# A change to a kernel

A Trainium2 kernel in raw Bass. Each change is traced through the code before it is run; then its result is given, and at the end why.

## The inputs

From the reference program:

~~~python
kernel_name = 'mk_gnn_resnorm_d2_gnn_r64_06a3cc'
~~~

The reference program's inputs, by name, type and shape:

~~~text
x: float32 [100000, 128]
src: int32 [25000]
dst: int32 [25000]
L0_gnn_W_msg: float32 [256, 128]
L0_gnn_b_msg: float32 [128]
L0_gnn_W_upd: float32 [256, 128]
L0_gnn_b_upd: float32 [128]
L1_gnn_W: float32 [128, 128]
L1_gnn_att_src: float32 [1, 4, 32]
L1_gnn_att_dst: float32 [1, 4, 32]
~~~

## The kernel

This version passes the check below. Parts that the changes do not touch are left out, as marked.

~~~python
from contextlib import ExitStack
import numpy as np
import concourse.bass as bass
from concourse import mybir
F32, BF16, F16, I32 = mybir.dt.float32, mybir.dt.bfloat16, mybir.dt.float16, mybir.dt.int32
ALU = mybir.AluOpType
ACT = mybir.ActivationFunctionType
AX = mybir.AxisListType
P = 128
EPS = 1e-5
ROOT_EPS = EPS ** 0.5
SLOPE = 0.2
BIG = 1e30
# ... lines 14 to 20 stand in the diff
SOFT_EXP = 18
# ... lines 22 to 28 stand in the diff
    E = src.shape[0]
    H, HD = att_src.shape[1], att_src.shape[2]
    T = -(-E // P)
    ST = 4
    NV = T // ST
    J = 4
    GROUP = P * J
# ... lines 36 to 42 stand in the diff
    D0 = C0 + NV + len(C_MORE)
    D_DENSE = NG - D0
    assert D_DENSE < NV
    assert D == P and T == NV * ST and N == FULL * GROUP + TAIL * J and NG == 4 * NV
# ... lines 47 to 57 stand in the diff
    x_main = x[0:FULL * GROUP, :].rearrange("(n p j) d -> n p (j d)", p=P, j=J)
    x_tail = x[FULL * GROUP:N, :].rearrange("(p j) d -> p (j d)", j=J)
    out_main = out[0:FULL * GROUP, :].rearrange("(n p j) d -> n p (j d)", p=P, j=J)
    out_tail = out[FULL * GROUP:N, :].rearrange("(p j) d -> p (j d)", j=J)
    with ExitStack() as ctx:
        def sb(name, shape, dt=F32):
            return ctx.enter_context(nc.sbuf_tensor(name, shape, dt))
        def sem(name):
            return ctx.enter_context(nc.semaphore(name))
        def sems(name, n):
            return [sem(f"{name}{k}") for k in range(n)]
        bank = ctx.enter_context(nc.psum_tensor("bank", [P, 8, 512], F32))
        rows = sb("rows", [P, T, D])
        src_i = sb("src_i", [P, T], I32)
        q_i = sb("q_i", [P, T], I32)
        place, counted, code, miss = sb("place", [P, 16]), sb("counted", [P, 16]), sb("code", [P, 8]), sb("miss", [P, 8])
        late_i, groups_due = sb("late_i", [P, LT], I32), sb("groups_due", [P, 1], I32)
        due = sb("due", [P, 1], I32)
        due_f = sb("due_f", [P, 1])
        next_first = sb("next_first", [P, 1], I32)
        same = sb("same", [P, T])
        is_last = sb("is_last", [P, T])
        not_last = sb("not_last", [P, T])
        in_first = sb("in_first", [P, T])
        in_tail = sb("in_tail", [P, T])
        dst_inner = sb("dst_inner", [P, T], I32)
        first_end = sb("first_end", [P, T])
        first_at = sb("first_at", [P, 1], I32)
        first_write = sb("first_write", [P, 1], I32)
        first_base = sb("first_base", [P, 1], I32)
        first_n = sb("first_n", [P, 2])
        first_w = sb("first_w", [P, H])
# ... lines 90 to 94 left out
        look = sb("look", [P, 2, T + 1], F16)
        first_half = sb("first_half", [P, 1])
        ends = sb("ends", [P, 2])
# ... lines 98 to 103 stand in the diff
        keys16 = hA.rearrange("p h t -> p (h t)")[:, 0:T].bitcast(F16)
        diff16 = hA.rearrange("p h t -> p (h t)")[:, T:T + P // 2].bitcast(F16)
        src_b2 = hB.rearrange("p h t -> p (h t)")[:, 0:4 * P].rearrange("p (k c) -> p k c", k=2)
        ge = hB.rearrange("p h t -> p (h t)")[:, 4 * P:6 * P].bitcast(F16).rearrange("p (k c) -> p k c", k=2)
# ... lines 108 to 112 left out
        ident = sb("ident", [P, P])
# ... lines 114 to 149 left out
        first_x1, first_h, first_sum, first_out = [y_e[:, 1, k * D:(k + 1) * D] for k in range(4)]
        first_self = x1_t[:, 0:D]
# ... lines 152 to 158 left out
        part = y_e[:, 0, :]
# ... lines 160 to 164 left out
        src_loaded, dst_loaded, w_loaded = sem("src_loaded"), sem("dst_loaded"), sem("w_loaded")
        att_loaded = sem("att_loaded")
        pool_const = sem("pool_const")
        keys_made, look_pe, look_ready, src_cols_saved = sem("keys_made"), sem("look_pe"), sem("look_ready"), sem("src_cols_saved")
        src_b_landed, ge_made, look_made, found = sems("src_b_landed", 4), sem("ge_made"), sem("look_made"), sem("found")
        code_made, q_made_rows = sem("code_made"), sem("q_made_rows")
        masks_made, masks_chain = sem("masks_made"), sem("masks_chain")
        setup_dve, setup_pe, weights_ready = sem("setup_dve"), sem("setup_pe"), sem("weights_ready")
        x_loaded, out_stored = sems("x_loaded", 4), sems("out_stored", 4)
        xt_made, xt_ready, yz_made = sem("xt_made"), sem("xt_ready"), sem("yz_made")
        stats_done, q_made, s_made, out_ready = sem("stats_done"), sem("q_made"), sem("s_made"), sem("out_ready")
        root_done, ms_made, root_o_done = sem("root_done"), sem("ms_made"), sem("root_o_done")
        src_landed, src_saved, scanned = sems("src_landed", 4), sems("src_saved", 2), sem("scanned")
        a1_made, at_ready, a2_made, ysrc_made = sem("a1_made"), sem("at_ready"), sem("a2_made"), sem("ysrc_made")
        carry_made, carry_ready, carry_done = sem("carry_made"), sem("carry_ready"), sem("carry_done")
        dst_landed = sems("dst_landed", 4)
        sums_made, e1_made, et_ready, e2_made = sem("sums_made"), sem("e1_made"), sem("et_ready"), sem("e2_made")
        delta_made, y_made, sq_done, r_made = sem("delta_made"), sem("y_made"), sem("sq_done"), sem("r_made")
        x1_made, e3_made, x1t_ready, e4_made = sem("x1_made"), sem("e3_made"), sem("x1t_ready"), sem("e4_made")
        a_kept = sem("a_kept")
        y_stored, node_stored = sems("y_stored", 2), sems("node_stored", 2)
        h_kept, h_stored = sem("h_kept"), sem("h_stored")
        late_idx_saved, late_idx_loaded = sem("late_idx_saved"), sem("late_idx_loaded")
        late_saved, late_loaded, late_scattered = sem("late_saved"), sem("late_loaded"), sem("late_scattered")
        due_made, h_loaded, first_h_landed, tail_carried = (sem("due_made"), sems("h_loaded", 4), sem("first_h_landed"),
                                                            sem("tail_carried"))
        ys_loaded, ds_landed = sems("ys_loaded", 4), sems("ds_landed", 4)
        sq2_done, c3_made, yt_ready, c4_made = sem("sq2_done"), sem("c3_made"), sem("yt_ready"), sem("c4_made")
        r2_made, h2_made = sem("r2_made"), sem("h2_made")
        alpha_made, soft_dve, soft_pe, soft_act = sem("alpha_made"), sem("soft_dve"), sem("soft_pe"), sem("soft_act")
        weighted, summed = sem("weighted"), sem("summed")
        sums_stored = sems("sums_stored", 4)
        first_x1_landed, first_sum_landed = sem("first_x1_landed"), sem("first_sum_landed")
        first_self_made, first_total, first_chain = sem("first_self_made"), sem("first_total"), sem("first_chain")
        first_root_done, first_fin, first_scattered = sem("first_root_done"), sem("first_fin"), sem("first_scattered")
        node_loaded = sems("node_loaded", 4)
# ... lines 201 to 206 stand in the diff
        def atleast(eng, s, value):
            if not isinstance(value, int) or value > 0:
# ... lines 209 to 219 left out
        def c_groups(v):
            g = C0 + v + sum(w < v for w in C_MORE)
            return [group(g + k) for k in range(2 if v in C_MORE else 1)]
# ... lines 223 to 228 stand in the diff
            return group(D0 + v - 1) if 0 < v <= D_DENSE else None
        def over_d_steps(step):
# ... lines 231 to 233 left out
            return v if v < 2 else 1 + v // 2
        def steps_of(b):
# ... lines 236 to 241 stand in the diff
            n, u, k = g
            return (n - 1, u - 1, 3) if k == 0 else (n - 1, u, k - 1)
        def parts_of(g):
            return TAIL if isinstance(g[0], int) and g[0] == NG - 1 else P
# ... lines 246 to 249 left out
        def src_buf(u):
            k = u % 4
# ... lines 252 to 257 stand in the diff
            return table[:, bass.ds(v * ST * D, ST * D)]
        LAST_C = group(D0 - 1)
        block = ctx.enter_context(nc.Block())
        @block.sync
        def _(sp):
# ... lines 263 to 267 left out
            sp.dma_start(b_rows, b_upd.rearrange("(a d) -> a d", a=1).to_broadcast([P, D])).then_inc(w_loaded, 16)
            sp.dma_start(bm_row, b_msg.rearrange("(a d) -> a d", a=1).to_broadcast([P, D])).then_inc(w_loaded, 16)
# ... lines 270 to 293 left out
            def store_out(g):
                n, u, k = g
                sp.wait_ge(out_ready, 2 * n + 2)
                if isinstance(n, int) and n == NG - 1:
                    sp.dma_start(out_tail, out_st[0:TAIL, k, :]).then_inc(out_stored[k], 16)
                elif isinstance(n, int):
                    sp.dma_start(out_main[n], out_st[:, k, :]).then_inc(out_stored[k], 16)
                else:
                    sp.dma_start(out_main[bass.ds(n, 1)].rearrange("a p f -> (a p) f"), out_st[:, k, :]
                                 ).then_inc(out_stored[k], 16)
            def ahead(g, by=3):
                n, u, k = g
                if isinstance(n, int) and n + by >= NG:
# ... lines 307 to 313 left out
            def load_src(u):
                atleast(sp, ge_made, u - 3)
                if u == 0:
                    sp.wait_ge(src_cols_saved, 32)
                sp.dma_start(src_buf(u), src_cols[2 * u:2 * u + 2, :].rearrange("(a t) p -> a (t p)", a=1
                                                                                ).to_broadcast([P, 2 * P])
                             ).then_inc(src_b_landed[u % 4], 16)
            def step_a(v, i, s, g, first):
                if v == 4:
# ... lines 323 to 329 stand in the diff
                sp.wait_ge(ysrc_made, v + 1)
                sp.dma_start(step_cols(src_rows, v), y_src[:, s % 2, :]).then_inc(src_saved[s % 2], 16)
# ... lines 332 to 339 stand in the diff
                sp.dma_start(node_rows[:, bass.ds(v * ST * D, ST * D)], node[:, s % 2, :]).then_inc(node_stored[s % 2], 16)
            def store_y(v, s):
                sp.wait_ge(y_made, v + 1)
                sp.dma_start(y_rows[:, bass.ds(v * ST * D, ST * D)], y_e[:, s % 2, :]).then_inc(y_stored[s % 2], 16)
            def store_h(v):
                sp.wait_ge(h_kept, v + 1)
                sp.dma_start(step_cols(h_rows, v), h_st).then_inc(h_stored, 16)
            def step_b(v, i, s, gs, first):
                for g in gs:
# ... lines 349 to 351 left out
                if not first:
# ... lines 353 to 358 left out
            def load_ys(v):
                atleast(sp, c3_made, v - 3)
                atleast(sp, sq2_done, v - 3)
                sp.dma_start(ring[:, v % 4, :], src_rows[:, bass.ds(v * ST * D, ST * D)]).then_inc(ys_loaded[v % 4], 16)
# ... lines 363 to 365 left out
            for v in range(4):
                load_ys(v)
# ... lines 368 to 379 stand in the diff
                    dense(g)
            over_c_steps(step_c)
# ... lines 382 to 387 left out
            def load_d(v):
                atleast(sp, total_made, v - 3)
                sp.dma_start(ring[:, v % 4, :], step_cols(node_rows, v)).then_inc(node_loaded[v % 4], 16)
                atleast(sp, parts_made, v - 3)
                sp.dma_start(h_buf(v), step_cols(h_rows, v)).then_inc(h_loaded[v % 4], 16)
            def store_sums(v):
                sp.wait_ge(summed, v * ST + ST)
                sp.dma_start(step_cols(src_rows, v), rows[:, v * ST:(v + 1) * ST, :].rearrange("p a d -> p (a d)")
# ... lines 396 to 403 stand in the diff
            def step_d(v, i, s, g, done):
                if v > 0:
# ... lines 406 to 409 left out
                    load_d(v + 3)
                if v >= 4:
# ... lines 412 to 418 stand in the diff
                    sp.wait_ge(out_stored[k], 16 * (NG // 4))
                for k in range(LS):
                    w = min(4, LT - 4 * k) * D
                    sp.dma_start(late_buf(k)[0:LP, 0:w], late_tiles[:, 4 * k * D:4 * k * D + w]).then_inc(late_loaded, 16)
# ... lines 423 to 428 left out
        def _(pool):
# ... lines 430 to 437 left out
            pool.memset(ident[:, :], 0.0).then_inc(pool_const, 1)
# ... lines 439 to 443 left out
            pool.affine_select(out=head_mask, in_=head_mask, compare_op=ALU.is_ge, fill=0.0, base=0,
                               pattern=[[-HD, H]], channel_multiplier=1).then_inc(pool_const, 1)
            pool.wait_ge(pool_const, 6)
            pool.affine_select(out=head_mask, in_=head_mask, compare_op=ALU.is_ge, fill=0.0, base=HD - 1,
                               pattern=[[HD, H]], channel_multiplier=-1).then_inc(pool_const, 1)
# ... lines 449 to 451 left out
            last_node, last_edge = pool.to_reg(N - 1), pool.to_reg(P * T - 1)
# ... lines 453 to 478 left out
            for v in range(NV):
# ... lines 480 to 482 left out
                for j in range(ST):
                    t = v * ST + j
                    pool.indirect_dma_start(tile_of(ring, k, j), None, y_rows.rearrange("p (t d) -> (p t) d", d=D),
                                            bass.IndirectOffsetOnAxis(ap=q_i[:, t:t + 1], axis=0),
                                            bounds_check=last_edge, oob_is_err=False).then_inc(ds_landed[k], 16)
# ... lines 488 to 490 left out
            pool.wait_ge(ge_made, NU)
            for dest, table, landed in ((first_x1, node_rows, first_x1_landed), (first_h, h_rows, first_h_landed)):
# ... lines 493 to 503 stand in the diff
                    pool.indirect_dma_start(first_sum, None, src_rows.rearrange("p (t d) -> (p t) d", d=D),
                                            bass.IndirectOffsetOnAxis(ap=first_at[:, :], axis=0)
                                            ).then_inc(first_sum_landed, 16)
# ... lines 507 to 514 stand in the diff
                pool.wait_ge(late_loaded, 16 * LS)
                for i in range(4 * k, min(4 * k + 4, LT)):
                    pool.indirect_dma_start(out[:, :], bass.IndirectOffsetOnAxis(ap=late_i[0:LP, i:i + 1], axis=0),
                                            late_buf(k)[0:LP, (i % 4) * D:(i % 4 + 1) * D], None, bounds_check=last_node,
                                            oob_is_err=False).then_inc(late_scattered, 16)
            pool.wait_ge(first_fin, 1)
            pool.indirect_dma_start(out[:, :], bass.IndirectOffsetOnAxis(ap=first_write[:, :], axis=0), first_out, None,
                                    bounds_check=last_node, oob_is_err=False).then_inc(first_scattered, 16)
            pool.wait_ge(out_scattered, 16 * T)
            pool.wait_ge(late_scattered, 16 * LT)
            pool.wait_ge(first_scattered, 16)
        @block.tensor
        def _(pe):
# ... lines 528 to 530 left out
            pe.transpose(bank[:, 0, 0:P], w_top, ident[:, :])
            pe.transpose(bank[:, 0, P:2 * P], w_bot, ident[:, :])
            pe.transpose(bank[:, 0, 2 * P:3 * P], w_cx, ident[:, :])
            pe.transpose(bank[:, 0, 3 * P:4 * P], w_nat, ident[:, :]).then_inc(setup_pe, 1)
            pe.transpose(bank[:, 1, 0:P], b_rows, ident[:, :])
            pe.transpose(bank[:, 1, P:2 * P], bm_row, ident[:, :]).then_inc(setup_pe, 1)
# ... lines 537 to 590 left out
            def look_setup(v):
                if v == 2:
                    pe.wait_ge(keys_made, 1)
                    pe.transpose(bank[:, 6, 0:P], src_half[:, 0:P], ident[:, :])
                    pe.transpose(bank[0:T - P, 6, P:2 * P], src_half[:, P:T], ident[:, :]).then_inc(look_pe, 1)
# ... lines 596 to 600 left out
            def look_up(u):
                pe.wait_ge(ge_made, u + 1)
                atleast(pe, found, u - 1)
                if u == 0:
                    pe.wait_ge(look_ready, 2)
                if u == A_NU:
                    pe.wait_ge(a_kept, NV)
                for a in range(2):
                    c = a * (T + 4)
                    pe.matmul(bank[:, look_bank(u), c:c + T + 1], ge[:, u % 2, a * P:(a + 1) * P], look[:, 0, :],
                              start=True, stop=False)
                    mm = pe.matmul(bank[:, look_bank(u), c:c + T + 1], ge[:, u % 2, a * P:(a + 1) * P], look[:, 1, :],
                                   start=False, stop=True)
                mm.then_inc(look_made, 1)
# ... lines 615 to 632 left out
            def e2(v, s):
                pe.wait_ge(et_ready, v + 1)
                atleast(pe, y_made, v)
                if v == 0:
                    pe.wait_ge(found, A_NU)
# ... lines 638 to 649 left out
            def e4(v):
                pe.wait_ge(x1t_ready, v + 1)
                for j in range(ST):
                    mm = pe.matmul(bank[:, 4 + j // 2, (j % 2) * HB:(j % 2 + 1) * HB], x1_t[:, j * P:(j + 1) * P],
                                   w_ha[:, :], start=True, stop=True)
                mm.then_inc(e4_made, 1)
# ... lines 656 to 669 stand in the diff
            pe.wait_ge(carry_ready, 1)
# ... lines 671 to 676 stand in the diff
                pe.wait_ge(soft_dve, count)
                pe.matmul(region, lhsT, rhs, start=True, stop=True).then_inc(soft_pe, 1)
            def c3(v, k):
# ... lines 680 to 682 left out
            def c4(v, k):
                pe.wait_ge(yt_ready, v + 1)
                atleast(pe, h2_made, v)
                if v == 0:
                    pe.wait_ge(soft_dve, SOFT_BACK1 + 1)
# ... lines 688 to 690 left out
                mm.then_inc(c4_made, 1)
            def step_c(v, i, s, gs, first):
                g = gs[0]
# ... lines 694 to 704 stand in the diff
                if first:
                    soft_matmul(SOFT_BACK1, back_from[:, :], hA[:, :, 0], bank[:, 6, 0:H])
                else:
# ... lines 708 to 714 left out
            soft_matmul(SOFT_BACK2, back_from[:, :], hA[:, :, 0], bank[:, 4, 0:H])
            soft_matmul(SOFT_SUM, carry_from[:, :], hA[:, :, T - 1], bank[:, 5, 0:H])
            soft_matmul(SOFT_BACK3, back_from[:, :], hA[:, :, 0], bank[:, 6, 0:H])
            def total_x1(v, s):
                pe.wait_ge(node_loaded[s], 16 * (v // 4 + 1))
                atleast(pe, fin_made, v - 3)
                pe.matmul(bank[:, 4 + s, :], ident[:, :], ring[:, s, :], start=True, stop=False)
            def total_terms(v, s):
                pe.wait_ge(parts_made, v + 1)
# ... lines 724 to 727 left out
            def step_d(v, i, s, g, done):
# ... lines 729 to 732 left out
                if v == 0:
                    pe.wait_ge(soft_dve, SOFT_W)
# ... lines 735 to 737 left out
            pe.matmul(bank[:, 1, 0:D], carry_from[:, :], rows[:, T - 1, :], start=True, stop=False).then_inc(tail_carried, 1)
            pe.wait_ge(first_x1_landed, 16)
            pe.matmul(bank[:, 1, 0:D], ident[:, :], first_x1, start=False, stop=False)
            pe.wait_ge(first_self_made, 1)
            pe.matmul(bank[:, 1, 0:D], ident[:, :], first_self, start=False, stop=False)
            pe.wait_ge(first_sum_landed, 16)
            pe.matmul(bank[:, 1, 0:D], ident[:, :], first_sum, start=False, stop=True).then_inc(first_total, 1)
        @block.scalar
        def _(act):
            def mean_square(out1, in_, squares_to):
                return nc.scalar.activation(squares_to, in_, ACT.Square, scale=float(D) ** -0.5, accum_out=out1)
            def dense_stats(g):
                n, u, k = g
                parts = parts_of(g)
                for half in range(2):
                    act.wait_ge(yz_made, 2 * n + half + 1)
                    for j in range(2):
                        last = mean_square(q_z[0:parts, half, j:j + 1], bank[0:parts, YZ_BANK + half, j * 256:j * 256 + 256],
                                           squares[0:parts, half, j, :])
                    last.then_inc(stats_done, 1)
# ... lines 758 to 761 left out
            def keep_a1(v, k):
                act.wait_ge(a1_made, v + 1)
                atleast(act, a2_made, v - 1)
                nc.scalar.copy(e_t[:, k, :], bank[:, 1, :]).then_inc(at_ready, 1)
            def keep_ysrc(v, i, s):
                act.wait_ge(a2_made, v + 1)
                atleast(act, src_saved[s % 2], 16 * (fills(v) - 1))
                nc.scalar.copy(y_src[:, s % 2, :], bank[:, 4, :]).then_inc(ysrc_made, 1)
# ... lines 770 to 777 left out
            def keep_e1(v, k):
# ... lines 779 to 782 left out
                nc.scalar.copy(e_t[:, k, :], bank[:, 1, :]).then_inc(et_ready, 1)
            def keep_e3(v):
                act.wait_ge(e3_made, v + 1)
                atleast(act, e4_made, v)
                nc.scalar.copy(x1_t[:, :], bank[:, 4, :]).then_inc(x1t_ready, 1)
            def edge_squares(v, rows_of, used, done):
                atleast(act, used, v)
                for j in range(ST):
                    last = mean_square(ms_e[:, j:j + 1], rows_of[:, j * D:(j + 1) * D], squares_e[:, j, :])
                last.then_inc(ms_made, 1)
# ... lines 793 to 817 left out
            def keep_c3(v, k):
                act.wait_ge(c3_made, v + 1)
                atleast(act, c4_made, v - 1)
                nc.scalar.copy(e_t[:, k, :], bank[:, 1, :]).then_inc(yt_ready, 1)
# ... lines 822 to 832 left out
            act.wait_ge(soft_dve, SOFT_EXP)
            nc.scalar.activation(hB[:, :, :], hB[:, :, :], ACT.Exp).then_inc(soft_act, 1)
            act.wait_ge(soft_dve, SOFT_EXP2)
            nc.scalar.activation(hC[:, :, :], hC[:, :, :], ACT.Exp).then_inc(soft_act, 1)
            nc.scalar.activation(eps_col[:, 3:4], eps_col[:, 0:1], ACT.Sqrt, bias=eps_col[:, 1:2])
            def keep_xt_d(g):
# ... lines 839 to 844 left out
                nc.scalar.copy(dst4, src4).then_inc(xt_ready, 1)
# ... lines 846 to 850 left out
            def finish(v):
# ... lines 852 to 856 left out
                    act.wait_ge(tail_carried, 1)
                for j in range(ST):
# ... lines 859 to 867 stand in the diff
                    dense_stats(done)
                if v in (1, 2):
# ... lines 870 to 886 left out
        def _(dve):
# ... lines 888 to 897 left out
            def make_masks():
# ... lines 899 to 918 left out
                v_.tensor_scalar(groups_due[:, :], due[:, :], 16.0, 16.0, ALU.mult, ALU.add).then_inc(due_made, 1)
# ... lines 920 to 931 left out
            def make_weights():
# ... lines 933 to 973 left out
                for bias, blocks in ((bias_yz, (0, 1)), (bias_y, (0, 0)), (bias_c, (2, 2))):
                    for c, m in enumerate(blocks):
                        last = v_.tensor_copy(bias[:, :].rearrange("p (a c) -> p a c", a=2)[:, :, c * D:(c + 1) * D],
# ... lines 977 to 1032 left out
            def reached(u):
                dve.wait_ge(src_b_landed[u % 4], 16 * (u // 4 + 1))
                atleast(dve, look_made, u - 1)
                v_.tensor_scalar(ge[:, u % 2, :], src_buf(u), first_half[:, :], None, ALU.is_gt).then_inc(ge_made, 1)
            def find(u):
                b = (6 if u < A_NU else 4) + u % 2
                dve.wait_ge(look_made, u + 1)
                both = bank[:, b, 0:2 * (T + 4)].rearrange("p (a t) -> p a t", a=2)
                c = 2 * u % 16
                v_.tensor_copy(counted[:, c:c + 2].rearrange("p (a t) -> p a t", t=1), both[:, :, T:T + 1])
                for a in range(2):
                    t = 2 * u + a
                    last = v_.scalar_tensor_tensor(both[:, a, 0:T], both[:, a, 0:T], src_half[:, t:t + 1], count_t[:, :],
                                                   ALU.is_equal, ALU.mult, accum_out=place[:, c + a:c + a + 1])
                last.then_inc(found, 1)
            def name_rows(m):
                t0, t1 = 8 * m, min(8 * m + 8, T)
                w = t1 - t0
                c = t0 % 16
                dve.wait_ge(found, t1 // 2)
                v_.tensor_scalar(miss[:, 0:w], place[:, c:c + w], 0.0, NO_ROW, ALU.is_equal, ALU.mult)
                v_.scalar_tensor_tensor(code[:, 0:w], counted[:, c:c + w], float(T), place[:, c:c + w], ALU.mult, ALU.add
                                        ).then_inc(code_made, 1)
                dve.wait_ge(code_made, m + 1)
                v_.scalar_tensor_tensor(q_i[:, t0:t1], code[:, 0:w], float(-T - 1), miss[:, 0:w], ALU.add, ALU.add
                                        ).then_inc(q_made_rows, 1)
# ... lines 1059 to 1085 left out
            def make_sums(v, i, s):
                k = 0
                atleast(dve, y_made, v)
                for j in range(ST):
                    t = v * ST + j
                    last = v_.scalar_tensor_tensor(delta[:, k, j * D:(j + 1) * D], carry_row[:, :], col(in_first, t), row(t),
                                                   ALU.mult, ALU.add)
                last.then_inc(sums_made, 1)
            def make_delta(v, s):
# ... lines 1095 to 1097 left out
                for j in range(ST):
                    c = slice(j * D, (j + 1) * D)
                    last = v_.scalar_tensor_tensor(delta[:, 0, c], bank[:, 7, c],
# ... lines 1101 to 1107 left out
            def make_x1(v, k, stored):
# ... lines 1109 to 1113 left out
                for j in range(ST):
                    c = slice(j * D, (j + 1) * D)
                    last = v_.tensor_scalar(node[:, k, c], y_e[:, k, c], r_e[:, j:j + 1], None, ALU.mult)
                last.then_inc(x1_made, 1)
# ... lines 1118 to 1141 left out
            def soft(ins, wait=True):
                chain["soft"] += 1
                ins.then_inc(soft_dve, 1)
                if wait:
                    dve.wait_ge(soft_dve, chain["soft"])
            def heads(buf):
                return buf[:, :, :]
            def bc(mask):
                return mask[:, :].rearrange("p (u t) -> p u t", u=1).to_broadcast([P, H, T])
            def back_scan(buf, first_value):
                for h in range(H):
                    last = v_.tensor_tensor_scan(buf[:, h, ::-1], not_last[:, ::-1], buf[:, h, ::-1], 0.0, ALU.mult, ALU.add)
                return last
            def add_carry(buf, mask, op=ALU.add):
                for h in range(H):
                    last = v_.scalar_tensor_tensor(buf[:, h, :], mask[:, :], carry4[:, h:h + 1], buf[:, h, :], ALU.mult, op)
                return last
            pen_last, pen_same, pen_first = node_a[:, 0, :], node_a[:, 1, :], node_a[:, 2, :]
            def spread_terms():
                dve.wait_ge(a_kept, NV)
                soft(v_.tensor_tensor(heads(hA), node_a[:, H:2 * H, :], bc(is_last), ALU.mult))
                soft(back_scan(hA, None), wait=False)
                assert chain["soft"] == SOFT_BACK1
                dve.wait_ge(soft_dve, chain["soft"])
                dve.wait_ge(soft_pe, 1)
# ... lines 1167 to 1179 left out
            def keep_h2(v, k):
# ... lines 1181 to 1185 left out
                for b in range(2):
                    last = v_.tensor_tensor(edge_a[:, :, bass.ds(v * ST + 2 * b, 2)],
                                            bank[:, 6 + b, 0:2 * HA].rearrange("p (j c) -> p c j", j=2)[:, D:HA, :],
                                            r_e[:, 2 * b:2 * b + 2].rearrange("p (u j) -> p u j", u=1
                                                                              ).to_broadcast([P, H, 2]), ALU.mult)
                last.then_inc(h2_made, 1)
            def alpha_add(v):
                now = bass.ds(v * ST, ST)
                dve.wait_ge(h2_made, v + 1)
                v_.tensor_tensor(hD[:, :, now], edge_a[:, :, now], hA[:, :, now], ALU.add).then_inc(alpha_made, 1)
            def alpha_leaky(v):
                now = bass.ds(v * ST, ST)
                dve.wait_ge(alpha_made, 3 * v + 1)
                v_.scalar_tensor_tensor(hD[:, :, now], hD[:, :, now], SLOPE, hD[:, :, now], ALU.mult, ALU.max
                                        ).then_inc(alpha_made, 1)
            def alpha_max(v):
# ... lines 1202 to 1213 stand in the diff
                if not first:
# ... lines 1215 to 1224 stand in the diff
                for g in gs[1:]:
                    keep_xt(g)
                    finish_dense(prior(g))
                if first:
# ... lines 1229 to 1240 stand in the diff
            for v in (NV - 2, NV - 1):
                alpha_add(v)
# ... lines 1243 to 1245 left out
            for h in range(H):
                last = v_.tensor_tensor_scan(hB[:, h, :], pen_same, hE[:, h, :], -BIG, ALU.add, ALU.max)
            soft(last)
            for h in range(H):
                last = v_.tensor_scalar(rest[:, h * P:(h + 1) * P], ident[:, :], hB[:, h, T - 1:T], None, ALU.mult)
            soft(last, wait=False)
            assert chain["soft"] == SOFT_MAX
# ... lines 1253 to 1256 left out
            dve.wait_ge(soft_pe, 2)
# ... lines 1258 to 1260 left out
            for h in range(H):
                last = v_.scalar_tensor_tensor(hE[:, h, :], pen_first, carry4[:, h:h + 1], hB[:, h, :], ALU.add, ALU.max)
            soft(last)
            soft(v_.tensor_tensor(heads(hA), heads(hE), bc(is_last), ALU.mult))
            soft(back_scan(hA, None), wait=False)
            assert chain["soft"] == SOFT_BACK2
            dve.wait_ge(soft_dve, chain["soft"])
            dve.wait_ge(soft_pe, 3)
            soft(v_.tensor_copy(carry4[:, :], bank[:, 4, 0:H]))
            soft(add_carry(hA, in_tail))
            soft(v_.tensor_tensor(heads(hB), heads(hD), heads(hA), ALU.subtract), wait=False)
            assert chain["soft"] == SOFT_EXP
            soft(v_.tensor_tensor(heads(hC), heads(hC), heads(hA), ALU.subtract))
            soft(v_.tensor_scalar(heads(hC), heads(hC), 0.0, None, ALU.min), wait=False)
            assert chain["soft"] == SOFT_EXP2
            dve.wait_ge(soft_act, 1)
            for h in range(H):
                last = v_.tensor_tensor_scan(hA[:, h, :], same[:, :], hB[:, h, :], 0.0, ALU.mult, ALU.add)
            soft(last, wait=False)
            assert chain["soft"] == SOFT_SUM
            dve.wait_ge(soft_dve, chain["soft"])
            dve.wait_ge(soft_pe, 4)
            soft(v_.tensor_copy(carry4[:, :], bank[:, 5, 0:H]))
            soft(add_carry(hA, in_first))
            dve.wait_ge(soft_act, 2)
            soft(v_.scalar_tensor_tensor(heads(hD), heads(hA), TINY, heads(hC), ALU.max, ALU.add))
            soft(v_.reciprocal(heads(hD), heads(hD)))
            soft(v_.tensor_tensor(heads(hA), heads(hD), bc(is_last), ALU.mult))
            soft(back_scan(hA, None), wait=False)
            assert chain["soft"] == SOFT_BACK3
            dve.wait_ge(soft_dve, chain["soft"])
# ... lines 1292 to 1314 stand in the diff
                if isinstance(t, int) and t == 0:
                    v_.tensor_copy(junk[:, 0:1], ident[:, 0:1]).then_inc(summed, 1)
                    return
                dve.wait_ge(summed, t)
                v_.scalar_tensor_tensor(row(t), row(t - 1), col(same, t), row(t), ALU.mult, ALU.add).then_inc(summed, 1)
# ... lines 1320 to 1329 stand in the diff
                if v >= 2:
                    dve.wait_ge(mv_made, batch(v - 2) + 1)
                for j in range(ST):
                    last = v_.bn_stats(bn6[:, k, j, :], bank[:, 4 + s % 4, j * D:(j + 1) * D])
                last.then_inc(stats_made, 1)
            def moments_of(b):
# ... lines 1336 to 1339 left out
                v_.tensor_tensor(m_diff[:, k, :], bn6[:, k, :, 1], bn6[:, k, :, 4], ALU.subtract).then_inc(diff_made, 1)
# ... lines 1341 to 1388 left out
            norms(NV - 1, NV - 1)
            moments_of(batch(NV - 1))
# ... lines 1391 to 1399 stand in the diff
            v_.tensor_tensor(first_mv[:, 1:2], first_bn[:, 2:3], first_bn[:, 5:6], ALU.add)
            first_step(v_.tensor_tensor(first_mv[:, 5:6], first_bn[:, 1:2], first_bn[:, 4:5], ALU.subtract))
# ... lines 1402 to 1410 left out
def kernel(**inputs):
# ... lines 1412 to 1415 left out
    for name in _INS:
        a = np.ascontiguousarray(inputs[name])
        arrays[f"in_{name}"] = a
        args.append(nc.dram_tensor(f"in_{name}", a.shape, mybir.dt.from_np(a.dtype), kind="ExternalInput").ap())
    n, d = inputs["x"].shape
    tiles = -(-inputs["src"].shape[0] // P)
    out = nc.dram_tensor("out", (n, d), F32, kind="ExternalOutput").ap()
    y_rows = nc.dram_tensor("y_rows", (P, tiles * d), F32, kind="Internal").ap()
    src_rows = nc.dram_tensor("src_rows", (P, tiles * d), F32, kind="Internal").ap()
# ... lines 1425 to 1432 stand in the diff
~~~

## The check

Each version is built for the chip and then run in the instruction-level simulator with its race detector on. The run must end, and the outputs must be finite and agree with the reference within bounds. A version can fail by a data race, a semaphore race, a deadlock, NaN or inf, wrong values, a read of memory that it has not written, or a refusal by the build. The simulator fills memory that was never written with NaN and refuses most reads of bytes that still belong to an earlier tile.

## Change 1, to the kernel above

~~~diff
--- before.py
+++ after.py
@@ -14,7 +14,8 @@
 TINY = 1e-30
 ROUND = 1.5 * 2.0 ** 30
 NO_ROW = 1e6
-LATE, LATE_COLS = 18, 196
+EARLY_FROM = ((0, 110), (28, 120))
+LATE_N = 2688
 SOFT_BACK1 = 2
 SOFT_MAX = 10
 SOFT_BACK2 = 15
@@ -22,7 +23,7 @@
 SOFT_EXP2 = 20
 SOFT_SUM = 21
 SOFT_BACK3 = 27
-SOFT_W = 31
+SOFT_W = 30
 def build(nc, x, src, dst, w_msg, b_msg, w_upd, b_upd, w_att, att_src, att_dst, out, y_rows, src_rows, node_rows, h_rows, src_cols,
           late_rows, late_idx):
     N, D = x.shape
@@ -36,7 +37,7 @@
     FULL = N // GROUP
     TAIL = (N - FULL * GROUP) // J
     NG = FULL + 1
-    C_MORE = range(30, NV, 2)
+    C_MORE = range(2, NV, 5)
     B_LESS = range(3, NV - 4, 5)
     B0 = NV
     C0 = B0 + NV - len(B_LESS)
@@ -47,11 +48,14 @@
     assert T * P - E < T and NV % 4 == 1
     NU = T // 2
     A_LOOK, A_NU = 8, 40
-    EARLY = P - LATE
-    LP = 126
-    LT = LATE * LATE_COLS // LP
+    LP = P
+    LT = LATE_N // LP
     LS = -(-LT // 4)
-    assert LT * LP == LATE * LATE_COLS and LATE_COLS == T and LS <= 8
+    late_parts, at = [], 0
+    for (v0, early), v1 in zip(EARLY_FROM, [v for v, _ in EARLY_FROM[1:]] + [NV]):
+        late_parts.append((v0, v1, early, at))
+        at += (P - early) * (v1 - v0) * ST
+    assert at == LATE_N == LT * LP and LS <= 8
     EDGES_LAST = E - (P - 1) * T
     HA, HB = D + H, D + 2 * H
     SENT = N
@@ -98,6 +102,7 @@
         heads_all = sb("heads_all", [P, 8 * H, T])
         node_a = heads_all[:, 0:2 * H, :]
         edge_a, hA, hB, hC, hD, hE = [heads_all[:, k * H:(k + 1) * H, :] for k in range(2, 8)]
+        edge_w, self_w = [buf.rearrange("p h t -> p (h t)").rearrange("p (t h) -> p t h", h=H) for buf in (hE, hD)]
         dst_i, dst_read, dst_write, iota_i = [hE[:, k, :].bitcast(I32) for k in range(4)]
         key_h, key_hi, key_lo, ones_t = [hD[:, k, :] for k in range(4)]
         src_t = hC.rearrange("p h t -> p (h t)")[:, 0:2 * P]
@@ -201,6 +206,7 @@
         parts_made, total_made, moments, norm_ready, fin_made = (sem("parts_made"), sem("total_made"), sem("moments"),
                                                                 sem("norm_ready"), sem("fin_made"))
         diff_made, m_sq_made = sem("diff_made"), sem("m_sq_made")
+        w_kept = sem("w_kept")
         stats_made, mv_made, rstd_made = sem("stats_made"), sem("mv_made"), sem("rstd_made")
         out_scattered = sem("out_scattered")
         XT_BANK, YZ_BANK = 0, 2
@@ -223,6 +229,9 @@
         def over_c_steps(step):
             for v in range(NV):
                 step(v, v // 4, v % 4, c_groups(v), v == 0)
+        def searches(v):
+            a, b = [min(A_NU + w + (w + 2) // 3, NU) for w in (v, v + 1)]
+            return range(a, b)
         def d_group(v):
             return group(D0 + v) if v < D_DENSE else None
         def d_prior(v):
@@ -236,6 +245,13 @@
             return range(b, b + 1) if b < 2 else range(2 * b - 2, min(2 * b, NV))
         def halves_of(b):
             return slice(steps_of(b)[0] % 2, steps_of(b)[-1] % 2 + 1)
+        W_STEPS = 6
+        w_slot = bank[:, 1, D:D + 2 * W_STEPS * 2 * ST * H].rearrange("p (s k c) -> p s k c", s=2, k=2)
+        def w_cols(k, v):
+            if v < W_STEPS:
+                return (edge_w, self_w)[k][:, v * ST:(v + 1) * ST, :].rearrange("p j (h u) -> p (j h) u", u=1)
+            a = v % W_STEPS * ST * H
+            return w_slot[:, v // W_STEPS % 2, k, a:a + ST * H].rearrange("p (g u) -> p g u", u=1)
         def is_end(v):
             return isinstance(v, int) and v == NV - 1
         def before(g):
@@ -252,6 +268,12 @@
             return src_b2[:, k, :] if k < 2 else y_e[:, 1, (k - 2) * 2 * P:(k - 1) * 2 * P]
         def h_buf(v):
             return (node if v % 4 < 2 else e_t)[:, v % 2, :]
+        def late_part(v):
+            return [part for part in late_parts if part[0] <= v < part[1]][0]
+        def late_of(table, part):
+            v0, v1, early, first = part
+            w = (v1 - v0) * ST
+            return table[first:first + (P - early) * w, :].rearrange("(q t) d -> q (t d)", t=w)
         def late_buf(k):
             return x_in[:, k, :] if k < 4 else out_st[:, k - 4, :]
         def step_cols(table, v):
@@ -323,7 +345,9 @@
                     sp.wait_ge(look_ready, 1)
                     sp.dma_start(src_cols[0:P, :], src_t[:, 0:P]).then_inc(src_cols_saved, 16)
                     sp.dma_start(src_cols[P:T, :], src_t[0:T - P, P:2 * P]).then_inc(src_cols_saved, 16)
-                    sp.dma_start(late_idx[:, :], dst_inner[EARLY:P, 0:LATE_COLS]).then_inc(late_idx_saved, 16)
+                    for part in late_parts:
+                        v0, v1, early, first = part
+                        sp.dma_start(late_of(late_idx, part), dst_inner[early:P, v0 * ST:v1 * ST]).then_inc(late_idx_saved, 16)
                 dense(g)
                 if 0 <= v - A_LOOK + 3 < A_NU:
                     load_src(v - A_LOOK + 3)
@@ -332,8 +356,8 @@
             for k in range(3):
                 load_x((k, 0, k))
             over_steps(0, step_a)
-            sp.wait_ge(late_idx_saved, 16)
-            sp.dma_start(late_i[0:LP, :], late_idx.rearrange("q t -> (q t)").rearrange("(p i) -> p i", i=LT)
+            sp.wait_ge(late_idx_saved, 16 * len(late_parts))
+            sp.dma_start(late_i[0:LP, :], late_idx.rearrange("(p i) u -> p (i u)", i=LT)
                          ).then_inc(late_idx_loaded, 16)
             def store_node(v, i, s):
                 sp.wait_ge(x1_made, v + 1)
@@ -368,12 +392,12 @@
             store_h(NV - 1)
             sp.wait_ge(y_stored[0], 16 * (NV // 2 + 1))
             sp.wait_ge(y_stored[1], 16 * (NV // 2))
-            for u in range(A_NU, A_NU + 4):
-                load_src(u)
+            for v in range(3):
+                for u in searches(v):
+                    load_src(u)
             def step_c(v, i, s, gs, first):
-                for u in (A_NU + 2 * v + 2, A_NU + 2 * v + 3):
-                    if v > 0 and u < NU:
-                        load_src(u)
+                for u in searches(v + 3):
+                    load_src(u)
                 if v > 0 and v + 3 < NV:
                     load_ys(v + 3)
                 for g in gs:
@@ -396,8 +420,9 @@
                              ).then_inc(sums_stored[v % 4], 16)
             def store_late(v):
                 sp.wait_ge(fin_made, v + 1)
-                sp.dma_start(step_cols(late_rows, v), rows[EARLY:P, v * ST:(v + 1) * ST, :].rearrange("p a d -> p (a d)")
-                             ).then_inc(late_saved, 16)
+                part = late_part(v)
+                sp.dma_start(step_cols(late_of(late_rows, part), v - part[0]),
+                             rows[part[2]:P, v * ST:(v + 1) * ST, :].rearrange("p a d -> p (a d)")).then_inc(late_saved, 16)
             for v in range(3):
                 load_d(v)
             store_out(LAST_C)
@@ -412,7 +437,7 @@
                     store_late(v - 4)
                 if done is not None:
                     store_out(done)
-            late_tiles = late_rows.rearrange("q (t d) -> (q t) d", d=D).rearrange("(p i) d -> p (i d)", i=LT)
+            late_tiles = late_rows.rearrange("(p i) d -> p (i d)", i=LT)
             def load_late():
                 sp.wait_ge(late_saved, 16 * NV)
                 for k in range(4):
@@ -493,11 +518,15 @@
                 pool.indirect_dma_start(dest, None, table.rearrange("p (t d) -> (p t) d", d=D),
                                         bass.IndirectOffsetOnAxis(ap=first_at[:, :], axis=0)).then_inc(landed, 16)
             pool.wait_ge(due_made, 1)
-            stores_due = pool.value_load(groups_due[EARLY - 1:EARLY, 0:1], min_val=16, max_val=16 * (NG // 4))
-            for k in range(4):
-                pool.wait_ge(out_stored[k], stores_due)
-            pool.tensor_tensor(due_f[:, :], ident[:, 0:1], ident[:, 0:1], ALU.subtract)
+            def wait_for_dense(early):
+                stores_due = pool.value_load(groups_due[early - 1:early, 0:1], min_val=16, max_val=16 * (NG // 4))
+                for k in range(4):
+                    pool.wait_ge(out_stored[k], stores_due)
+                pool.tensor_tensor(due_f[:, :], ident[:, 0:1], ident[:, 0:1], ALU.subtract)
             for v in range(NV):
+                v0, _, early, _ = late_part(v)
+                if v == v0:
+                    wait_for_dense(early)
                 if v == NV - 1:
                     for k in range(4):
                         pool.wait_ge(sums_stored[k], 16 * ((NV - 1 - k) // 4 + 1))
@@ -507,8 +536,8 @@
                 pool.wait_ge(fin_made, v + 1)
                 for j in range(ST):
                     t = v * ST + j
-                    pool.indirect_dma_start(out[:, :], bass.IndirectOffsetOnAxis(ap=dst_inner[0:EARLY, t:t + 1], axis=0),
-                                            rows[0:EARLY, t, :], None, bounds_check=last_node, oob_is_err=False
+                    pool.indirect_dma_start(out[:, :], bass.IndirectOffsetOnAxis(ap=dst_inner[0:early, t:t + 1], axis=0),
+                                            rows[0:early, t, :], None, bounds_check=last_node, oob_is_err=False
                                             ).then_inc(out_scattered, 16)
             pool.wait_ge(late_idx_loaded, 16)
             for k in range(LS):
@@ -656,14 +685,15 @@
             def step_b(v, i, s, gs, first):
                 for g in gs:
                     transpose_x(g)
+                if v >= 2:
+                    e4(v - 2)
+                for g in gs:
                     make_yz(prior(g))
                 e2(v, s)
                 if not first:
                     e3(v - 1, (s + 1) % 2)
                 if not is_end(v):
                     e1(v + 1, i, s + 1)
-                if not first:
-                    e4(v - 1)
             e1(0, 0, 0)
             pe.wait_ge(scanned, T)
             pe.wait_ge(ysrc_made, NV)
@@ -671,6 +701,7 @@
             pe.matmul(bank[:, 5, 0:D], carry_from[:, :], rows[:, T - 1, :], start=True, stop=True)
             pe.matmul(bank[:, 5, D:D + 1], carry_from[:, :], deg[:, T - 1:T], start=True, stop=True).then_inc(carry_made, 1)
             over_b_steps(step_b)
+            e4(NV - 2)
             e3(NV - 1, (NV - 1) % 2)
             e4(NV - 1)
             def soft_matmul(count, lhsT, rhs, region):
@@ -694,11 +725,11 @@
                 transpose_x(g)
                 if not first:
                     c3(v - 1, (s + 1) % 2)
-                if A_NU + 2 * v < NU:
-                    look_up(A_NU + 2 * v)
+                for u in searches(v)[0:1]:
+                    look_up(u)
                 make_yz(prior(g))
-                if A_NU + 2 * v + 1 < NU:
-                    look_up(A_NU + 2 * v + 1)
+                for u in searches(v)[1:2]:
+                    look_up(u)
                 for g in gs[1:]:
                     transpose_x(g)
                     make_yz(prior(g))
@@ -859,9 +890,23 @@
                     last = nc.scalar.activation(rows[:, v * ST + j, :], bank[:, 4 + v % 4, j * D:(j + 1) * D], ACT.Identity,
                                                 bias=shift[:, v % 2, j:j + 1], scale=rstd[:, v % 2, j:j + 1])
                 last.then_inc(fin_made, 1)
+            def keep_weights(c):
+                if c == 1:
+                    act.wait_ge(soft_dve, SOFT_W + 1)
+                    act.wait_ge(soft_pe, 2)
+                if c >= 3:
+                    act.wait_ge(weighted, W_STEPS * (c - 1))
+                    act.wait_ge(parts_made, W_STEPS * (c - 1))
+                n = min(W_STEPS * ST, T - c * W_STEPS * ST)
+                for k, kept in enumerate((edge_w, self_w)):
+                    last = nc.scalar.copy(w_slot[:, c % 2, k, 0:n * H],
+                                          kept[:, c * W_STEPS * ST:c * W_STEPS * ST + n, :].rearrange("p t h -> p (t h)"))
+                last.then_inc(w_kept, 1)
             def step_d(v, i, s, g, done):
                 if g is not None:
                     keep_xt_d(g)
+                if v == 2 or (v > W_STEPS and v % W_STEPS == 3 and (v // W_STEPS + 1) * W_STEPS < NV):
+                    keep_weights(v // W_STEPS + 1)
                 if v >= 5:
                     finish(v - 3)
                 if done is not None:
@@ -1202,12 +1247,15 @@
                 now = bass.ds(v * ST, ST)
                 dve.wait_ge(alpha_made, 3 * v + 2)
                 v_.tensor_tensor(hE[:, :, now], hE[:, :, now], hD[:, :, now], ALU.max).then_inc(alpha_made, 1)
+            def end_of_four(u):
+                if u % 4 == 3 or u == NU - 1:
+                    name_rows(u // 4)
             def step_c(v, i, s, gs, first):
                 g = gs[0]
-                u0 = A_NU + 2 * v
+                now, later = searches(v), searches(v + 1)
                 if first:
-                    reached(u0)
-                    reached(u0 + 1)
+                    for u in now:
+                        reached(u)
                 if v >= 2:
                     alpha_add(v - 2)
                 keep_xt(g)
@@ -1215,10 +1263,11 @@
                     make_r2(v - 1)
                 if v >= 2:
                     alpha_leaky(v - 2)
-                if u0 < NU:
-                    find(u0)
-                    if u0 + 2 < NU:
-                        reached(u0 + 2)
+                for u in now[0:1]:
+                    find(u)
+                    end_of_four(u)
+                for u in later[0:1]:
+                    reached(u)
                 if v >= 2:
                     alpha_max(v - 2)
                 finish_dense(prior(g))
@@ -1229,12 +1278,11 @@
                     spread_terms()
                 else:
                     keep_h2(v - 1, (s + 1) % 2)
-                if u0 < NU:
-                    find(u0 + 1)
-                    if u0 + 3 < NU:
-                        reached(u0 + 3)
-                    if v % 2 == 1 or u0 + 2 == NU:
-                        name_rows((u0 + 1) // 4)
+                for u in now[1:2]:
+                    find(u)
+                    end_of_four(u)
+                for u in later[1:2]:
+                    reached(u)
             over_c_steps(step_c)
             make_r2(NV - 1)
             keep_h2(NV - 1, (NV - 1) % 2)
@@ -1292,23 +1340,23 @@
             dve.wait_ge(soft_pe, 5)
             soft(v_.tensor_copy(carry4[:, :], bank[:, 6, 0:H]))
             soft(add_carry(hA, in_tail))
-            soft(v_.tensor_tensor(heads(hE), heads(hB), heads(hA), ALU.mult))
-            soft(v_.tensor_scalar(heads(hE), heads(hE), 1.0, None, ALU.add))
+            soft(v_.tensor_tensor(edge_w.rearrange("p t h -> p h t"), heads(hB), heads(hA), ALU.mult))
             assert chain["soft"] == SOFT_W
-            soft(v_.tensor_tensor(heads(hC), heads(hC), heads(hA), ALU.mult))
-            soft(v_.tensor_scalar(heads(hC), heads(hC), 1.0, None, ALU.add))
+            soft(v_.tensor_tensor(self_w.rearrange("p t h -> p h t"), heads(hC), heads(hA), ALU.mult))
             def first_step(ins, wait=True):
                 chain["first"] += 1
                 ins.then_inc(first_chain, 1)
                 if wait:
                     dve.wait_ge(first_chain, chain["first"])
             def first_weights():
-                soft(v_.tensor_tensor(heads(hB), heads(hC), bc(first_end), ALU.mult))
+                soft(v_.tensor_tensor(heads(hB), self_w.rearrange("p t h -> p h t"), bc(first_end), ALU.mult))
                 first_step(v_.tensor_reduce(first_w[:, :], heads(hB), AX.X, ALU.add))
             def weight(v):
-                r = rows[:, bass.ds(v * ST, ST), :].rearrange("p j (h c) -> p j h c", c=HD)
-                w = hE[:, :, bass.ds(v * ST, ST)].rearrange("p h (j u) -> p j h u", u=1).to_broadcast([P, ST, H, HD])
-                v_.tensor_tensor(r, r, w, ALU.mult).then_inc(weighted, 1)
+                r = rows[:, bass.ds(v * ST, ST), :].rearrange("p j (h c) -> p (j h) c", c=HD)
+                if v >= W_STEPS:
+                    dve.wait_ge(w_kept, v // W_STEPS)
+                w = w_cols(0, v).to_broadcast([P, ST * H, HD])
+                v_.scalar_tensor_tensor(r, w, 1.0, r, ALU.add, ALU.mult).then_inc(weighted, 1)
             def edge_sum(v, j):
                 t = v * ST + j
                 dve.wait_ge(weighted, v + 1)
@@ -1320,10 +1368,10 @@
             def self_part(v, s):
                 k = s % 2
                 dve.wait_ge(h_loaded[v % 4], 16 * (v // 4 + 1))
-                hd = h_buf(v).rearrange("p (j h c) -> p j h c", h=H, c=HD)
-                w = hC[:, :, bass.ds(v * ST, ST)].rearrange("p h (j u) -> p j h u", u=1).to_broadcast([P, ST, H, HD])
-                v_.tensor_tensor(self_term[:, k, :].rearrange("p (j h c) -> p j h c", h=H, c=HD), hd, w, ALU.mult
-                                 ).then_inc(parts_made, 1)
+                hd = h_buf(v).rearrange("p (g c) -> p g c", c=HD)
+                w = w_cols(1, v).to_broadcast([P, ST * H, HD])
+                v_.scalar_tensor_tensor(self_term[:, k, :].rearrange("p (g c) -> p g c", c=HD), w, 1.0, hd, ALU.add, ALU.mult
+                                        ).then_inc(parts_made, 1)
             def norms(v, s):
                 k = s % 2
                 dve.wait_ge(total_made, v + 1)
@@ -1391,9 +1439,9 @@
             scales(batch(NV - 1))
             first_weights()
             dve.wait_ge(first_h_landed, 16)
-            v_.tensor_tensor(first_self.rearrange("p (h c) -> p h c", c=HD), first_h.rearrange("p (h c) -> p h c", c=HD),
-                             first_w[:, :].rearrange("p (h u) -> p h u", u=1).to_broadcast([P, H, HD]), ALU.mult
-                             ).then_inc(first_self_made, 1)
+            v_.scalar_tensor_tensor(first_self.rearrange("p (h c) -> p h c", c=HD),
+                                    first_w[:, :].rearrange("p (h u) -> p h u", u=1).to_broadcast([P, H, HD]), 1.0,
+                                    first_h.rearrange("p (h c) -> p h c", c=HD), ALU.add, ALU.mult).then_inc(first_self_made, 1)
             dve.wait_ge(first_total, 1)
             first_step(v_.bn_stats(first_bn[:, :], bank[:, 1, 0:D]))
             v_.tensor_tensor(first_mv[:, 0:1], first_bn[:, 1:2], first_bn[:, 4:5], ALU.add)
@@ -1425,8 +1473,8 @@
     node_rows = nc.dram_tensor("node_rows", (P, tiles * d), F32, kind="Internal").ap()
     h_rows = nc.dram_tensor("h_rows", (P, tiles * d), F32, kind="Internal").ap()
     src_cols = nc.dram_tensor("src_cols", (tiles, P), F32, kind="Internal").ap()
-    late_rows = nc.dram_tensor("late_rows", (LATE, LATE_COLS * d), F32, kind="Internal").ap()
-    late_idx = nc.dram_tensor("late_idx", (LATE, LATE_COLS), I32, kind="Internal").ap()
+    late_rows = nc.dram_tensor("late_rows", (LATE_N, d), F32, kind="Internal").ap()
+    late_idx = nc.dram_tensor("late_idx", (LATE_N, 1), I32, kind="Internal").ap()
     build(nc, *args, out, y_rows, src_rows, node_rows, h_rows, src_cols, late_rows, late_idx)
     result = run_bass_kernel_spmd(nc, [arrays], core_ids=[0])
     return result.results[0]["out"]
~~~

### Trace

1. The hunks, in order.
- Constants: LATE and LATE_COLS become EARLY_FROM and LATE_N = 2688. SOFT_W goes 31 to 30. C_MORE becomes range(2, NV, 5).
- `late_parts`, LP = P, and new LT and LS.
- `edge_w` and `self_w` alias hE and hD; semaphore `w_kept` is new.
- `searches(v)`, `w_slot` in PSUM bank 1, `w_cols`, `late_part`, `late_of`.
- SP: two late_idx stores, the late_i load, the load_src schedule, store_late.
- Pool: `wait_for_dense`, called per part.
- PE: e4 moves one step later in phase B; look_up follows `searches`.
- ACT: `keep_weights`, writing bank 1.
- DVE: the step_c search order, soft weights without +1, and `weight`, `self_part` and `first_self` fused.
- DRAM: late_rows and late_idx are reshaped.

2. Sizes. The old assert makes LATE_COLS == T, so T = 196, NV = 49, NU = 98. `ge` ends at float 6P = 768 of hB, and H = 4 gives 784; HD = 32. C_MORE had 10 members (30..48) and has 10 now (2, 7, .., 47). With 9 members in B_LESS, C0 = 89, D0 = 148 and D_DENSE = 48 < 49, so those asserts hold.

3. Late parts. Part one is 18 * 28 * 4 = 2016 rows and part two is 8 * 21 * 4 = 672. The sum is 2688 = 21 * 128, with LS = 6. `late_of(late_idx, part)` is [18, 112], matching `dst_inner[110:128, 0:112]`, and then [8, 84] for columns 112 to 195. `store_late` uses `v - part[0]` over the same (q, t) order, so row and index agree. Two stores give 32 on late_idx_saved, and SP waits for `16 * len(late_parts)` = 32. This closes.

4. Could Pool's second `wait_for_dense(120)` at v = 28 hang? It waits for more of out_stored. The dense stores are issued by SP's step_d, and the printed waits there (fin_made, out_ready, total_made, parts_made, summed) do not include out_scattered. Pool is only delayed. `due_f` is a scratch write made twice by Pool, and no printed line reads it after. No cycle is shown.

5. Searches. The start is 40 + v + (v+2)//3: v=0 gives 40, 41; v=1 gives 42; v=2 gives 43; v=3 gives 44, 45; v=42 gives 96, 97; later steps give none. SP preloads 40..43, then 44, 45 in step 0, where load_src(45) needs ge_made >= 42. DVE runs `reached(40)` and `reached(41)` at the start of step 0, which gives 42. At v=3, u=49 needs 46, and `reached(45)` runs in DVE step 2. It waits look_made >= 44, which is look_up(43) in PE step 2, before `find(43)` returns. In general the last load of step v needs only the last reached of searches(v), made in DVE step v-1. No deadlock here.

6. Does name_rows still see all its columns? `end_of_four(u)` fires after u = 43, 47, .., 95 and 97; u = 97 gives m = 24 with w = 4, and found is waited to 98. `place` holds eight searches, so the next four do not overwrite it. The gather of step v needs u up to about 2v + 3: v=47 needs 95, found at step 41. The order is early enough.

7. PE phase B. Step v now runs transpose_x, e4(v-2), make_yz, e2(v), e3(v-1), e1(v+1). The tail runs e4(NV-2), e3(NV-1), e4(NV-1), so each e4 runs once. `keep_e3` waits `atleast(act, e4_made, v)`, and e4(v-2) still precedes e3(v-1). The only new predecessor of e4(v-1) is the next transpose_x. Its waits and the DVE and ACT order of phase B are left out; no printed line closes a cycle.

8. Soft chain. SOFT_BACK3 = 27, the copy is 28, add_carry 29, edge_w 30 = SOFT_W, self_w 31. hE is last read in the hA product before SOFT_BACK2, and hD in the is_last product before SOFT_BACK3; both are waited. The +1 moves into `ALU.add, ALU.mult` with scalar 1.0, which gives (w + 1) * r. first_w sums self_w under `first_end` and gets the +1 later, equal where exactly one end is marked. Operands: one PSUM input and one SBUF input, which is legal.

9. The slots. w_slot covers columns 128 to 512 of bank 1: 2 slots * 2 kinds * 96 columns. keep_weights runs at v = 2 (c=1), 9 (c=2), 15 (c=3), .., 45 (c=8). For c=8, n = min(24, 196 - 192) = 4. `weight(48)` waits w_kept >= 8. Bytes in each slot are ready before their read.

10. Is a slot overwritten while read? For c >= 3, ACT waits weighted and parts_made >= 6(c-1): c=3 waits 12, so slot 1's steps 6 to 11 are finished. c=2 fills slot 0, which has no earlier reader, as steps 0 to 5 read SBUF. By bytes the reuse is ordered.

11. By bank? Both slots lie in bank 1 on all 128 partitions. At v=9 ACT executes `nc.scalar.copy(w_slot[:, c % 2, k, 0:n * H], ...)` with c=2, with no wait on DVE at all. DVE's `weight(v)` and `self_part(v)` for v = 6..11 read slot 1 through `w_cols`, needing only w_kept >= 1 for the weights. At c=3 the wait of 12 lets ACT write slot 1 while DVE reads slot 0 for steps 12 to 17. Neither engine is held off the bank by the other.

12. Does a different column make it safe? The Trainium skill's page on PSUM says two engines in one bank and quadrant collide even at disjoint columns, VectorE reads against ScalarE writes included, with error 1004, wrong reads and dropped writes; its rule is to guard by bank and quadrant, not by address. The double slot overlaps exactly what that rule forbids. DVE makes two PSUM reads of 512 elements per step, so an overlap with ACT's two copies is likely in one of the refills c = 2 to 8.

13. Other bank 1 users. c=1 waits soft_dve >= 31 and soft_pe >= 2, past the C-phase work. The final `pe.matmul(bank[:, 1, 0:D], ...)` follows lines left out; `total_terms` waits parts_made, and if the last one precedes this matmul, the DVE reads are over. first_total orders the closing bn_stats.

14. Weighing. The index schedules, late parts, chain counts and slot reuse hold where printed. The one fault found is the unordered sharing of PSUM bank 1 by ACT refills and DVE reads, first met at the c=2 refill in step 9. The forecast is a bank conflict, with the doubt that a check by bytes alone would let it through.

Verdict before the run: it fails with a data race (chance of passing: 38 in 100).

### Result

The version failed with a data race.

~~~text
PsumBankConflict: PSUM bank conflict (core 0): Activation WRITE(bank) and the earlier DVE READ(bank) both use PSUM bank 1, partitions 0-31, and nothing orders them: the earlier instruction is DVE instruction #2940 and engine Activation is only synchronized with DVE instructions through #2937.
Prior Instruction I-21047 : DVE TensorScalarPtr wait:S[w_kept]>=1 out=[dt.float32@rows_set+4608:[[25088, 128], [1, 512]]] in=[dt.float32@bank_set+880:[[4096, 128], [1, 16], [0, 32]], 1, dt.float32@rows_set+4608:[[25088, 128], [1, 512]]] op0=AluOpType.add reverse0=False op1=AluOpType.mult reverse1=False apply_transpose=False is_tensor_scalar_addr=False is_scalar_tensor_tensor=True is_tensor_tensor_scan=False negate_second_output=False  update:S[weighted]++1
Current Instruction I-14331 : ACT TensorCopy out=[dt.float32@bank_set+640:[[4096, 128], [1, 96]]] in=[dt.float32@heads_all_set+5680:[[6272, 128], [1, 96]]] 
~~~

## Trying a fix

Step 11 found it. ACT's write at 640 is `keep_weights(2)` filling slot 0; DVE #2940, reading 880, is `weight(9)` on slot 1; ACT reaches only #2937. A repair can order bank 1: DVE copying for itself does, without a handshake that could deadlock.

~~~diff
--- before.py
+++ after.py
@@ -891,21 +891,7 @@
                                                 bias=shift[:, v % 2, j:j + 1], scale=rstd[:, v % 2, j:j + 1])
                 last.then_inc(fin_made, 1)
-            def keep_weights(c):
-                if c == 1:
-                    act.wait_ge(soft_dve, SOFT_W + 1)
-                    act.wait_ge(soft_pe, 2)
-                if c >= 3:
-                    act.wait_ge(weighted, W_STEPS * (c - 1))
-                    act.wait_ge(parts_made, W_STEPS * (c - 1))
-                n = min(W_STEPS * ST, T - c * W_STEPS * ST)
-                for k, kept in enumerate((edge_w, self_w)):
-                    last = nc.scalar.copy(w_slot[:, c % 2, k, 0:n * H],
-                                          kept[:, c * W_STEPS * ST:c * W_STEPS * ST + n, :].rearrange("p t h -> p (t h)"))
-                last.then_inc(w_kept, 1)
             def step_d(v, i, s, g, done):
                 if g is not None:
                     keep_xt_d(g)
-                if v == 2 or (v > W_STEPS and v % W_STEPS == 3 and (v // W_STEPS + 1) * W_STEPS < NV):
-                    keep_weights(v // W_STEPS + 1)
                 if v >= 5:
                     finish(v - 3)
@@ -1352,5 +1338,13 @@
                 soft(v_.tensor_tensor(heads(hB), self_w.rearrange("p t h -> p h t"), bc(first_end), ALU.mult))
                 first_step(v_.tensor_reduce(first_w[:, :], heads(hB), AX.X, ALU.add))
+            def keep_weights(c):
+                n = min(W_STEPS * ST, T - c * W_STEPS * ST)
+                for k, kept in enumerate((edge_w, self_w)):
+                    last = v_.tensor_copy(w_slot[:, c % 2, k, 0:n * H],
+                                          kept[:, c * W_STEPS * ST:c * W_STEPS * ST + n, :].rearrange("p t h -> p (t h)"))
+                last.then_inc(w_kept, 1)
             def weight(v):
+                if v % W_STEPS == 3 and (v // W_STEPS + 1) * W_STEPS < NV:
+                    keep_weights(v // W_STEPS + 1)
                 r = rows[:, bass.ds(v * ST, ST), :].rearrange("p j (h c) -> p (j h) c", c=HD)
                 if v >= W_STEPS:
@@ -1369,4 +1363,6 @@
                 k = s % 2
                 dve.wait_ge(h_loaded[v % 4], 16 * (v // 4 + 1))
+                if v >= W_STEPS:
+                    dve.wait_ge(w_kept, v // W_STEPS)
                 hd = h_buf(v).rearrange("p (g c) -> p g c", c=HD)
                 w = w_cols(1, v).to_broadcast([P, ST * H, HD])
~~~

The weight refills and their readers now share DVE's queue, so no ACT write meets them in bank 1. Refills c = 1 to 8 are issued in `weight(3)` to `weight(45)`, three steps before use, and both readers wait on w_kept. The slot's former readers are four or more steps back. The doubt is the left-out order of `self_part`, PE's closing matmul in bank 1, and any fault so far hidden later in the run. These are likely sound. Chance of passing: 80 in 100.

The patched version failed with a data race.

~~~text
RaceCondition: Single-core race (core 0)
WRITE(due_f) without proper synchronization with prior op WRITE(due_f) which is Pool instruction #611, but this WRITE is only synchronized with Pool instructions through #20.
Prior Instruction I-3603 :  PL TensorTensor wait:S[out_stored3]>=R[Pool_tmp_load_groups_due_3590] out=[dt.float32@due_f_set:[[1, 128], [1, 1]]] in=[dt.float32@ident_set:[[128, 128], [1, 1]], dt.float32@ident_set:[[128, 128], [1, 1]]] op=AluOpType.subtract 
Current Instruction I-3757 :  PL TensorTensor wait:S[out_stored3]>=R[Pool_tmp_load_groups_due_3744] out=[dt.float32@due_f_set:[[1, 128], [1, 1]]] in=[dt.float32@ident_set:[[128, 128], [1, 1]], dt.float32@ident_set:[[128, 128], [1, 1]]] op=AluOpType.subtract 
~~~

### A second try, on top of the first

The bank 1 conflict is gone from the message, and a second fault that it hid now shows. The prior op, I-3603 (Pool #611), is the `due_f` write of `wait_for_dense(110)` at v = 0; the current op, I-3757, is that of `wait_for_dense(120)` at v = 28. Pool is synchronized with its own instructions only through #20, and the first `tensor_tensor` carries no increment. The old kernel made this write once; change 1's helper makes it twice with nothing between. The repair supplies a completion that Pool waits on. `due_made` serves: it stands at 1 when Pool passes its first wait, so the first write's increment makes 2 and the second call waits for 2. Later increments follow the ones already counted.

~~~diff
--- before.py
+++ after.py
@@ -519,13 +519,14 @@
                                         bass.IndirectOffsetOnAxis(ap=first_at[:, :], axis=0)).then_inc(landed, 16)
             pool.wait_ge(due_made, 1)
-            def wait_for_dense(early):
+            def wait_for_dense(k_part, early):
+                pool.wait_ge(due_made, k_part + 1)
                 stores_due = pool.value_load(groups_due[early - 1:early, 0:1], min_val=16, max_val=16 * (NG // 4))
                 for k in range(4):
                     pool.wait_ge(out_stored[k], stores_due)
-                pool.tensor_tensor(due_f[:, :], ident[:, 0:1], ident[:, 0:1], ALU.subtract)
+                pool.tensor_tensor(due_f[:, :], ident[:, 0:1], ident[:, 0:1], ALU.subtract).then_inc(due_made, 1)
             for v in range(NV):
                 v0, _, early, _ = late_part(v)
                 if v == v0:
-                    wait_for_dense(early)
+                    wait_for_dense(late_parts.index(late_part(v)), early)
                 if v == NV - 1:
                     for k in range(4):
~~~

The second write to `due_f` now follows a wait that counts the first one's completion, so the pair is ordered. Pool waits only for its own earlier instruction, which adds no cycle. The counts are 1 from DVE and one from each call, needing 1 and then 2. The risk is a left-out use of `due_made`, or a further fault behind this one in the late scatters or the closing steps, though their counts traced well. Chance of passing: 80 in 100.

The patched version passed the check.

The run confirms the two try patches together; the version was not run on a chip. They cure both reported races, giving up ACT's share of the refill copies and adding one Pool wait. The new wait in `self_part` was tested by no run alone. That a handshake "could deadlock", and that `due_made` "stands at 1", rest partly on left-out DVE lines.

## Why change 1 failed

The first rule is the one on the Trainium skill's PSUM page: two engines are kept apart by bank and quadrant, not by address. `keep_weights(2)` passes neither `if`, so no wait in it holds its copies off DVE's reads. Before the change both weight tables were read from SBUF, so these reads and their source shared no PSUM bank.

The second rule is the check's: off TensorE, two writes of the same bytes need an order even on one engine. For Pool the skill's GPSIMD page gives a general ground, that program order is no barrier between the Q7 cores. It does not reach this pair, since both writes start at the same partition and each core writes the same partitions in both. Before the change there was one such write and nothing to order. Here both writes cover the same partitions with the same difference, and no printed line reads `due_f`, so the second race shows no wrong value. The second patch does order the two writes, but as far as the printed lines show it satisfies the check and changes no result.

A chip would be harmed by the first fault if the accesses overlapped: the PSUM page measured a collision error for ScalarE writes against VectorE reads on one bank and quadrant, with wrong reads. This kernel on a chip is not run.

The trace in hindsight. Steps 11 and 12 decided it, at the right refill, though the "dropped writes" of step 12 do not fit this pair: the page says that a write colliding only with a read landed intact. Step 11's "no wait on DVE at all" holds for `keep_weights(2)` itself; the message shows ACT ordered with DVE up to a point by earlier waits, which the printed lines do not name.

The first result settles step 14's doubt: the check goes by bank, not by bytes. The c = 3 overlap of step 11 is neither shown nor refuted.

Step 14's "one fault found" was not all. Step 4 had the second in hand: it saw `due_f` written twice by Pool, asked who reads it, and did not ask what orders the two writes. The first fault hid it until the try moved the copies.

Steps 7 and 13 rested partly on left-out lines. The patched version leaves the final matmul on bank 1 as it was and passes in the simulator.

To carry over. When a change lets two engines use one PSUM bank, as the double buffer does here, check the order of every access by bank and quadrant, since disjoint slots in that bank do not separate them. Look first at a refill whose wait is skipped because its own slot has no earlier reader. When a line that ran once becomes a helper that is called twice, check its scratch write against itself as well.
